# A change to a kernel

A Trainium2 kernel in Tile. Each change is traced through the code before it is run; then its result is given, and at the end why.

## The reference

~~~python
import numpy as np
import jax
import jax.numpy as jnp
def _softmax(x, axis=-1):
    return jax.nn.softmax(x, axis=axis)
def _gelu(x):
    return jax.nn.gelu(x, approximate=True)
def _silu(x):
    return jax.nn.silu(x)
def _sigmoid(x):
    return jax.nn.sigmoid(x)
def _layernorm(x, axis=-1, eps=1e-05):
    m = jnp.mean(x, axis=axis, keepdims=True)
    v = jnp.var(x, axis=axis, keepdims=True)
    return (x - m) / jnp.sqrt(v + eps)
def _scatter_add(tgt, idx, src, axis=0):
    return tgt.at[idx].add(src)
def _segment_sum(src, seg, n):
    return jax.ops.segment_sum(src, seg, n)
kernel_name = 'mk_seq_postln_d1_jaxref_r8_abd0ee'
def setup_inputs(seed: int=0):
    np.random.seed(seed)
    _w = jnp.asarray
    def _L0_attn_setup():
        import jax, jax.numpy as jnp
        import numpy as np
        MAX_WAVELENGTH = 10000.0
        NEG_INF = -1000000000.0
        def apply_rope(x):
            S, D = (x.shape[1], x.shape[-1])
            inv_freq = 1.0 / MAX_WAVELENGTH ** (jnp.arange(0, D, 2, dtype=jnp.float32) / D)
            t = jnp.arange(S, dtype=jnp.float32)[:, None] * inv_freq[None, :]
            emb = jnp.concatenate([t, t], axis=-1)
            cos = jnp.cos(emb)[None, :, None, :].astype(x.dtype)
            sin = jnp.sin(emb)[None, :, None, :].astype(x.dtype)
            x1, x2 = jnp.split(x, 2, axis=-1)
            rotated = jnp.concatenate([-x2, x1], axis=-1)
            return x * cos + rotated * sin
        key = jax.random.key(seed)
        k1, k2, k3 = jax.random.split(key, 3)
        B, S, dim = (2, 256, 128)
        x = jax.random.normal(k1, (B, S, dim), dtype=jnp.float32)
        w_qkv = jax.random.normal(k2, (dim, 3 * dim), dtype=jnp.float32) * dim ** (-0.5)
        w_proj = jax.random.normal(k3, (dim, dim), dtype=jnp.float32) * dim ** (-0.5)
        b_proj = jnp.zeros((dim,), dtype=jnp.float32)
        return {'x': x, 'w_qkv': w_qkv, 'w_proj': w_proj, 'b_proj': b_proj}
    _L0_attn_in = _L0_attn_setup()
    def _L0_ffn_setup():
        import jax, jax.numpy as jnp
        import numpy as np
        N_EMBD = 128
        NUM_EXPERTS = 8
        TOP_K = 2
        D_FF = 4 * N_EMBD
        B, S = (4, 256)
        key = jax.random.key(seed)
        ks = jax.random.split(key, 7)
        scale = lambda fan_in: 1.0 / np.sqrt(fan_in)
        x = jax.random.normal(ks[0], (B, S, N_EMBD), dtype=jnp.float32)
        W_router = jax.random.normal(ks[1], (N_EMBD, NUM_EXPERTS), dtype=jnp.float32) * scale(N_EMBD)
        b_router = jnp.zeros((NUM_EXPERTS,), dtype=jnp.float32)
        W1 = jax.random.normal(ks[2], (NUM_EXPERTS, N_EMBD, D_FF), dtype=jnp.float32) * scale(N_EMBD)
        b1 = jnp.zeros((NUM_EXPERTS, D_FF), dtype=jnp.float32)
        W2 = jax.random.normal(ks[3], (NUM_EXPERTS, D_FF, N_EMBD), dtype=jnp.float32) * scale(D_FF)
        b2 = jnpp = jnp.zeros((NUM_EXPERTS, N_EMBD), dtype=jnp.float32)
        return {'x': x, 'W_router': W_router, 'b_router': b_router, 'W1': W1, 'b1': b1, 'W2': W2, 'b2': b2}
    _L0_ffn_in = _L0_ffn_setup()
    _d = {'L0_attn_x': _L0_attn_in['x'], 'L0_attn_w_qkv': _L0_attn_in['w_qkv'], 'L0_attn_w_proj': _L0_attn_in['w_proj'], 'L0_attn_b_proj': _L0_attn_in['b_proj'], 'L0_ffn_W_router': _L0_ffn_in['W_router'], 'L0_ffn_b_router': _L0_ffn_in['b_router'], 'L0_ffn_W1': _L0_ffn_in['W1'], 'L0_ffn_b1': _L0_ffn_in['b1'], 'L0_ffn_W2': _L0_ffn_in['W2'], 'L0_ffn_b2': _L0_ffn_in['b2']}
    _x0 = _d['L0_attn_x']
    _d['L0_attn_x'] = jax.random.normal(jax.random.fold_in(jax.random.key(seed), 1), (16, 256, 128), dtype=_x0.dtype)
    del _x0
    return _d
def reference(L0_attn_x, L0_attn_w_qkv, L0_attn_w_proj, L0_attn_b_proj, L0_ffn_W_router, L0_ffn_b_router, L0_ffn_W1, L0_ffn_b1, L0_ffn_W2, L0_ffn_b2):
    def _L0_attn_ref(x, w_qkv, w_proj, b_proj):
        import jax, jax.numpy as jnp
        import numpy as np
        MAX_WAVELENGTH = 10000.0
        NEG_INF = -1000000000.0
        def apply_rope(x):
            S, D = (x.shape[1], x.shape[-1])
            inv_freq = 1.0 / MAX_WAVELENGTH ** (jnp.arange(0, D, 2, dtype=jnp.float32) / D)
            t = jnp.arange(S, dtype=jnp.float32)[:, None] * inv_freq[None, :]
            emb = jnp.concatenate([t, t], axis=-1)
            cos = jnp.cos(emb)[None, :, None, :].astype(x.dtype)
            sin = jnp.sin(emb)[None, :, None, :].astype(x.dtype)
            x1, x2 = jnp.split(x, 2, axis=-1)
            rotated = jnp.concatenate([-x2, x1], axis=-1)
            return x * cos + rotated * sin
        B, S, dim = x.shape
        heads = 16
        head_dim = dim // heads
        scale = head_dim ** (-0.5)
        qkv = x @ w_qkv
        qkv = qkv.reshape(B, S, 3, heads, head_dim)
        Q, K, V = (qkv[:, :, 0], qkv[:, :, 1], qkv[:, :, 2])
        Q = apply_rope(Q)
        K = apply_rope(K)
        attn = jnp.einsum('bqhd,bkhd->bhqk', Q, K) * scale
        causal = jnp.tril(jnp.ones((S, S), dtype=bool))[None, None]
        attn = jnp.where(causal, attn, jnp.asarray(NEG_INF, attn.dtype))
        attn = jax.nn.softmax(attn, axis=-1)
        out = jnp.einsum('bhqk,bkhd->bqhd', attn, V).reshape(B, S, dim)
        return out @ w_proj + b_proj
    def _L0_ffn_ref(x, W_router, b_router, W1, b1, W2, b2):
        import jax, jax.numpy as jnp
        import numpy as np
        N_EMBD = 128
        NUM_EXPERTS = 8
        TOP_K = 2
        D_FF = 4 * N_EMBD
        B, S = (4, 256)
        Bv, Sv, D = x.shape
        flat_x = x.reshape(-1, D)
        T = flat_x.shape[0]
        logits = flat_x @ W_router + b_router
        top_vals, top_idx = jax.lax.top_k(logits, TOP_K)
        neg_inf = jnp.full_like(logits, -jnp.inf)
        sparse_logits = neg_inf.at[jnp.arange(T)[:, None], top_idx].set(top_vals)
        router_weights = jax.nn.softmax(sparse_logits, axis=-1)
        final_output = jnp.zeros_like(flat_x)
        for e in range(NUM_EXPERTS):
            expert_mask = jnp.any(top_idx == e, axis=-1)
            h = jax.nn.relu(flat_x @ W1[e] + b1[e])
            y = h @ W2[e] + b2[e]
            w = router_weights[:, e] * expert_mask.astype(x.dtype)
            final_output = final_output + y * w[:, None]
        return final_output.reshape(Bv, Sv, D)
    x = L0_attn_x
    x = _layernorm(x + _L0_attn_ref(x, L0_attn_w_qkv, L0_attn_w_proj, L0_attn_b_proj), axis=-1)
    x = _layernorm(x + _L0_ffn_ref(x, L0_ffn_W_router, L0_ffn_b_router, L0_ffn_W1, L0_ffn_b1, L0_ffn_W2, L0_ffn_b2), axis=-1)
    return x
~~~

## The kernel

This version passes the check below.

~~~python
from contextlib import ExitStack
import numpy as np
import concourse.bass as bass
import concourse.tile as tile
from concourse import mybir
from concourse.bass import ts
from concourse.masks import make_identity
from concourse._compat import with_exitstack
F32 = mybir.dt.float32
AF = mybir.ActivationFunctionType
ALU = mybir.AluOpType
AX = mybir.AxisListType
PSUM = bass.MemoryType.PSUM
P = 128
HEADS = 16
HD = 8
GROUPS = 4
EPS = 1e-5
MASKED = -1e30
@with_exitstack
def kernel_body(
    ctx: ExitStack,
    tc: tile.TileContext,
    x: bass.AP,
    w_qkv: bass.AP,
    w_proj: bass.AP,
    b_proj: bass.AP,
    w_router: bass.AP,
    b_router: bass.AP,
    w1: bass.AP,
    b1: bass.AP,
    w2: bass.AP,
    b2: bass.AP,
    rope: bass.AP,
    rows: bass.AP,
    out: bass.AP,
):
    nc = tc.nc
    B, S, D = x.shape
    E, _, FF = w1.shape
    NT = S // P
    FC = FF // P
    BB = 2
    G = BB * NT
    TB = G * P
    x_t = x.rearrange("b (t p) d -> p (b t) d", p=P)
    out_t = out.rearrange("b (t p) d -> p (b t) d", p=P)
    const = ctx.enter_context(tc.tile_pool(name="const", bufs=1))
    p2 = ctx.enter_context(tc.tile_pool(name="p2", bufs=2))
    p3 = ctx.enter_context(tc.tile_pool(name="p3", bufs=3))
    p4 = ctx.enter_context(tc.tile_pool(name="p4", bufs=4))
    ps_sc = ctx.enter_context(tc.tile_pool(name="ps_sc", bufs=2, space=PSUM))
    ps_tr = ctx.enter_context(tc.tile_pool(name="ps_tr", bufs=1, space=PSUM))
    ps_av = ctx.enter_context(tc.tile_pool(name="ps_av", bufs=1, space=PSUM))
    ps_misc = ctx.enter_context(tc.tile_pool(name="ps_misc", bufs=1, space=PSUM))
    ps_h = ctx.enter_context(tc.tile_pool(name="ps_h", bufs=2, space=PSUM))
    ps_y = ctx.enter_context(tc.tile_pool(name="ps_y", bufs=1, space=PSUM))
    xs = [const.tile([P, NT, D], F32, tag=f"x{b}", name=f"x{b}") for b in range(B)]
    wqkv_sb = const.tile([P, 3, D], F32, name="wqkv_sb")
    rope_sb = const.tile([P, 2, 2, S], F32, name="rope_sb")
    rows_sb = const.tile([P, GROUPS], F32, name="rows_sb")
    wproj_sb = const.tile([P, D], F32, name="wproj_sb")
    bproj_sb = const.tile([P, D], F32, name="bproj_sb")
    wr_sb = const.tile([P, E], F32, name="wr_sb")
    br_sb = const.tile([P, E], F32, name="br_sb")
    b1_sb = const.tile([P, E, FC], F32, name="b1_sb")
    w1_sb = const.tile([P, E, FF], F32, name="w1_sb")
    w2_sb = const.tile([P, E, FC, D], F32, name="w2_sb")
    b2_sb = const.tile([G * E, G, D], F32, name="b2_sb")
    def load_x(b):
        nc.sync.dma_start(xs[b], x_t[:, b * NT : (b + 1) * NT, :])
    load_x(0)
    nc.scalar.dma_start(wqkv_sb, w_qkv.rearrange("d (s e) -> d s e", s=3))
    nc.sync.dma_start(rope_sb, rope.rearrange("p (a c s) -> p a c s", a=2, c=2))
    nc.scalar.dma_start(rows_sb, rows)
    nc.scalar.dma_start(wproj_sb, w_proj)
    nc.scalar.dma_start(
        bproj_sb, b_proj.rearrange("(o d) -> o d", o=1).to_broadcast([P, D])
    )
    load_x(1)
    nc.sync.dma_start(wr_sb, w_router)
    nc.sync.dma_start(
        br_sb, b_router.rearrange("(o e) -> o e", o=1).to_broadcast([P, E])
    )
    with nc.allow_non_contiguous_dma(reason="a bias per partition, once"):
        nc.sync.dma_start(b1_sb, b1.rearrange("e (c p) -> p e c", p=P))
    nc.gpsimd.memset(b2_sb, 0.0)
    for g in range(G):
        nc.sync.dma_start(b2_sb[g * E : (g + 1) * E, g, :], b2)
    for e in range(E):
        nc.sync.dma_start(w1_sb[:, e, :], w1[e])
        nc.sync.dma_start(w2_sb[:, e, :, :], w2[e].rearrange("(c p) d -> p c d", p=P))
        if e + 2 < B:
            load_x(e + 2)
    for b in range(E + 2, B):
        load_x(b)
    ident = const.tile([P, P], F32, name="ident")
    make_identity(nc, ident)
    causal = const.tile([P, 4, P], F32, name="causal")
    nc.gpsimd.memset(causal, 0.0)
    nc.gpsimd.affine_select(
        out=causal,
        in_=causal,
        compare_op=ALU.is_ge,
        fill=MASKED,
        base=0,
        pattern=[[0, 4], [-1, P]],
        channel_multiplier=1,
    )
    rank = const.tile([P, G, E], F32, name="rank")
    for e in range(E):
        nc.gpsimd.memset(rank[:, :, e : e + 1], float(E - e))
    neg_half = const.tile([P, G], F32, name="neg_half")
    nc.gpsimd.memset(neg_half, -0.5)
    wsw_sb = const.tile([P, 2, D], F32, name="wsw_sb")
    for s in range(2):
        src = wqkv_sb[:, s, :].rearrange("p (h t i) -> p h t i", t=2, i=HD // 2)
        dst = wsw_sb[:, s, :].rearrange("p (h t i) -> p h t i", t=2, i=HD // 2)
        for t in range(2):
            nc.vector.tensor_copy(dst[:, :, t, :], src[:, :, 1 - t, :])
    def normalize(dst, r, n, tag):
        mv = p4.tile([P, n, 2], F32, tag=f"mv{tag}", name="mv")
        for t in range(n):
            st = p4.tile([P, 6], F32, tag=f"st{tag}", name="st")
            nc.vector.bn_stats(st, r[:, t, :])
            nc.vector.bn_aggr(mv[:, t, :], st)
        rstd = p4.tile([P, n], F32, tag=f"rstd{tag}", name="rstd")
        nc.gpsimd.tensor_scalar(rstd, mv[:, :, 1], EPS, None, ALU.add)
        nc.gpsimd.tensor_tensor(rstd, rstd, neg_half[:, :n], ALU.pow)
        for t in range(n):
            nc.vector.tensor_scalar(
                dst[:, t, :],
                r[:, t, :],
                mv[:, t, 0:1],
                rstd[:, t : t + 1],
                ALU.subtract,
                ALU.mult,
            )
    def attention(b, x1):
        xt = xs[b]
        xb = p2.tile([P, NT, D], F32, tag="xb", name="xb")
        for t in range(NT):
            nc.gpsimd.tensor_tensor(xb[:, t, :], xt[:, t, :], bproj_sb, ALU.add)
        pst = ps_misc.tile([P, S], F32, tag="misc", name="ps_xT")
        for t in range(NT):
            nc.tensor.transpose(pst[:, ts(t, P)], xt[:, t, :], ident)
        xT = p2.tile([P, S], F32, tag="xT", name="xT")
        nc.scalar.copy(xT, pst)
        yield
        turned = []
        for s in range(2):
            psq = ps_misc.tile([P, 2, S], F32, tag="misc", name="ps_qk")
            nc.tensor.matmul(
                psq[:, 0, :], wqkv_sb[:, s, :], xT, start=True, stop=True
            )
            nc.tensor.matmul(psq[:, 1, :], wsw_sb[:, s, :], xT, start=True, stop=True)
            parts = p2.tile([P, 2, S], F32, tag="parts", name="parts")
            nc.vector.tensor_tensor(parts, psq, rope_sb[:, s, :, :], ALU.mult)
            qk = p2.tile([P, S], F32, tag=f"qk{s}", name="qk")
            nc.vector.tensor_tensor(qk, parts[:, 0, :], parts[:, 1, :], ALU.add)
            turned.append(qk)
            yield
        qT, kT = turned
        kTm = p2.tile([P, 4, S], F32, tag="kTm", name="kTm")
        for j in range(4):
            nc.vector.tensor_scalar(
                kTm[:, j, :], kT, rows_sb[:, j : j + 1], None, ALU.mult
            )
        vaug = p2.tile([P, NT, HEADS, HD + 1], F32, tag="vaug", name="vaug")
        nc.gpsimd.memset(vaug[:, :, :, HD : HD + 1], 1.0)
        psv = ps_misc.tile([P, NT, D], F32, tag="misc", name="ps_v")
        for t in range(NT):
            nc.tensor.matmul(
                psv[:, t, :], xT[:, ts(t, P)], wqkv_sb[:, 2, :], start=True, stop=True
            )
        for t in range(NT):
            nc.scalar.copy(
                vaug[:, t, :, 0:HD],
                psv[:, t, :].rearrange("p (h d) -> p h d", d=HD),
            )
        yield
        units = [(0, g, range(4)) for g in range(GROUPS)]
        units += [(1, g, range(jj, jj + 2)) for jj in (0, 2) for g in range(GROUPS)]
        probs, probsT, av = {}, {}, {}
        def scores(i):
            qi, g, js = units[i]
            nk = (qi + 1) * P
            rg = slice(32 * g, 32 * g + 32)
            ps = ps_sc.tile([P, len(js), nk], F32, tag="sc", name="ps_sc")
            nc.tensor.matmul(
                ps,
                qT[rg, ts(qi, P)],
                kTm[rg, js[0] : js[0] + len(js), 0:nk],
                start=True,
                stop=True,
            )
            diag = ps[:, :, qi * P : nk]
            nc.vector.tensor_tensor(diag, diag, causal[:, : len(js), :], ALU.add)
            nmax = p4.tile([P, 4], F32, tag="nmax", name="nmax")
            nc.vector.tensor_reduce(
                nmax[:, : len(js)], ps, AX.X, ALU.max, negate=True
            )
            pr = p3.tile([P, len(js), nk], F32, tag="pr", name="pr")
            for n in range(len(js)):
                nc.scalar.activation(
                    pr[:, n, :], ps[:, n, :], AF.Exp, bias=nmax[:, n : n + 1]
                )
            probs[i] = pr
        def turn(i):
            pr = probs.pop(i).rearrange("p j k -> p (j k)")
            ps = ps_tr.tile([P, 4, P], F32, tag="tr", name="ps_tr")
            for n in range(4):
                nc.tensor.transpose(ps[:, n, :], pr[:, ts(n, P)], ident)
            pT = p3.tile([P, 4, P], F32, tag="pT", name="pT")
            if i % 3 == 2:
                nc.scalar.copy(pT, ps)
            else:
                nc.vector.tensor_copy(pT, ps)
            probsT[i] = pT
        def weigh(i):
            qi, g, js = units[i]
            pT = probsT.pop(i)
            if qi not in av:
                av[qi] = ps_av.tile([P, HEADS, 16], F32, tag="av", name="ps_av")
            for n, j in enumerate(js):
                h = 4 * g + j
                for kt in range(qi + 1):
                    nc.tensor.matmul(
                        av[qi][:, h, 0 : HD + 1],
                        pT[:, n * (qi + 1) + kt, :],
                        vaug[:, kt, h, :],
                        start=(kt == 0),
                        stop=(kt == qi),
                    )
        def finish(qi):
            rec = p2.tile([P, HEADS, 1], F32, tag="rec", name="rec")
            nc.vector.reciprocal(rec, av[qi][:, :, HD : HD + 1])
            o = p2.tile([P, HEADS, HD], F32, tag="o", name="o")
            nc.vector.tensor_tensor(
                o, av[qi][:, :, 0:HD], rec.to_broadcast([P, HEADS, HD]), ALU.mult
            )
            yield
            pso = ps_misc.tile([P, P], F32, tag="misc", name="ps_oT")
            nc.tensor.transpose(pso, o.rearrange("p h d -> p (h d)"), ident)
            oT = p2.tile([P, P], F32, tag="oT", name="oT")
            nc.scalar.copy(oT, pso)
            yield
            psp = ps_misc.tile([P, D], F32, tag="misc", name="ps_proj")
            nc.tensor.matmul(psp, oT, wproj_sb, start=True, stop=True)
            r = p2.tile([P, 1, D], F32, tag="r", name="r")
            nc.vector.tensor_tensor(r[:, 0, :], psp, xb[:, qi, :], ALU.add)
            normalize(x1[:, qi : qi + 1, :], r, 1, "a")
            yield
        last = {u[0]: i for i, u in enumerate(units)}
        ending = []
        for i in range(len(units) + 3):
            if i < len(units):
                scores(i)
            if 2 <= i < len(units) + 2:
                turn(i - 2)
            if ending and next(ending[0], True):
                ending.pop(0)
            if i >= 3:
                weigh(i - 3)
                qi = units[i - 3][0]
                if last[qi] == i - 3:
                    ending.append(finish(qi))
                    next(ending[-1])
            yield
        for f in ending:
            for _ in f:
                yield
    def experts(blk, x1):
        psx = ps_misc.tile([P, TB], F32, tag="misc", name="ps_x1T")
        for g in range(G):
            nc.tensor.transpose(psx[:, ts(g, P)], x1[:, g, :], ident)
        x1T = p2.tile([P, TB], F32, tag="x1T", name="x1T")
        nc.scalar.copy(x1T, psx)
        yield
        psl = ps_misc.tile([P, G, E], F32, tag="misc", name="ps_lg")
        for g in range(G):
            nc.tensor.matmul(
                psl[:, g, :], x1T[:, ts(g, P)], wr_sb, start=True, stop=True
            )
        def small(name, last=E):
            return p2.tile([P, G, last], F32, tag=name, name=name)
        def wide(t):
            return t.to_broadcast([P, G, E])
        V = nc.vector
        lg = small("lg")
        for g in range(G):
            V.tensor_tensor(lg[:, g, :], psl[:, g, :], br_sb, ALU.add)
        def first_max(v, tag):
            m, key, k = small(f"m{tag}", 1), small(f"key{tag}"), small(f"k{tag}", 1)
            hot = small(f"hot{tag}")
            V.tensor_reduce(m, v, AX.X, ALU.max)
            V.tensor_tensor(key, v, wide(m), ALU.is_equal)
            V.tensor_tensor(key, key, rank, ALU.mult)
            V.tensor_reduce(k, key, AX.X, ALU.max)
            V.tensor_tensor(hot, key, wide(k), ALU.is_equal)
            return m, hot
        m1, hot1 = first_max(lg, "1")
        rest = small("rest")
        V.scalar_tensor_tensor(rest, hot1, -3e38, lg, ALU.mult, ALU.add)
        _, hot2 = first_max(rest, "2")
        V.tensor_tensor(hot1, hot1, hot2, ALU.add)
        ex = small("ex")
        V.tensor_tensor(ex, lg, wide(m1), ALU.subtract)
        nc.scalar.activation(ex, ex, AF.Exp)
        V.tensor_tensor(ex, ex, hot1, ALU.mult)
        total = small("total", 1)
        V.tensor_reduce(total, ex, AX.X, ALU.add)
        V.reciprocal(total, total)
        wt = small("wt")
        V.tensor_tensor(wt, ex, wide(total), ALU.mult)
        yield
        acc = p2.tile([P, G, D], F32, tag="acc", name="acc")
        psy = None
        def output_biases():
            psw = ps_misc.tile([G * E, P], F32, tag="misc", name="ps_wT")
            nc.tensor.matmul(
                psw, wt.rearrange("p g e -> p (g e)"), ident, start=True, stop=True
            )
            wT = p2.tile([G * E, P], F32, tag="wT", name="wT")
            nc.scalar.copy(wT, psw)
            yield
            psb = ps_misc.tile([P, G, D], F32, tag="misc", name="ps_b2")
            nc.tensor.matmul(psb, wT, b2_sb, start=True, stop=True)
            V.tensor_tensor(acc, psb, x1, ALU.add)
            yield
        biases = output_biases()
        hidden = {}
        for e in range(E + 1):
            if e < E:
                hT = p2.tile([P, FC, TB], F32, tag="hT", name="hT")
                hidden[e] = hT
            if e > 0:
                psy = ps_y.tile([P, G, D], F32, tag="y", name="ps_y")
            for c in range(max(FC, G)):
                if e < E and c < FC:
                    psh = ps_h.tile([P, TB], F32, tag="h", name="ps_h")
                    nc.tensor.matmul(
                        psh, w1_sb[:, e, ts(c, P)], x1T, start=True, stop=True
                    )
                    nc.scalar.activation(
                        hidden[e][:, c, :], psh, AF.Relu, bias=b1_sb[:, e, c : c + 1]
                    )
                if e == 0 and c > 0:
                    next(biases, None)
                if e > 0 and c < G:
                    for f in range(FC):
                        nc.tensor.matmul(
                            psy[:, c, :],
                            hidden[e - 1][:, f, ts(c, P)],
                            w2_sb[:, e - 1, f, :],
                            start=(f == 0),
                            stop=(f == FC - 1),
                        )
                yield
            if e > 0:
                for g in range(G):
                    V.scalar_tensor_tensor(
                        acc[:, g, :],
                        psy[:, g, :],
                        wt[:, g, e - 1 : e],
                        acc[:, g, :],
                        ALU.mult,
                        ALU.add,
                    )
        y = p2.tile([P, G, D], F32, tag="yout", name="yout")
        normalize(y, acc, G, "f")
        nc.sync.dma_start(out_t[:, blk * G : (blk + 1) * G, :], y)
        yield
    ATT_STEPS, FFN_STEPS = 44, 39
    before = None
    for blk in range(B // BB + 1):
        x1 = None
        attn = iter(())
        if blk < B // BB:
            x1 = p2.tile([P, G, D], F32, tag="x1", name="x1")
            def both(blk=blk, x1=x1):
                for n in range(BB):
                    yield from attention(blk * BB + n, x1[:, n * NT : (n + 1) * NT, :])
            attn = both()
        ffn = experts(blk - 1, before) if before is not None else iter(())
        owed = 0
        for _ in attn:
            owed += FFN_STEPS
            while owed >= ATT_STEPS:
                owed -= ATT_STEPS
                next(ffn, None)
        for _ in ffn:
            pass
        before = x1
_INS = [
    "L0_attn_x",
    "L0_attn_w_qkv",
    "L0_attn_w_proj",
    "L0_attn_b_proj",
    "L0_ffn_W_router",
    "L0_ffn_b_router",
    "L0_ffn_W1",
    "L0_ffn_b1",
    "L0_ffn_W2",
    "L0_ffn_b2",
]
_OUTS = [((16, 256, 128), "float32")]
def _rope(S):
    inv = (1.0 / np.float32(10000.0) ** (np.arange(0, HD, 2, dtype=np.float32) / HD)).astype(np.float32)
    t = np.arange(S, dtype=np.float32)[None, :] * np.concatenate([inv, inv])[:, None]
    sign = np.where(np.arange(HD) < HD // 2, -1.0, 1.0)[:, None]
    cos, sin = np.cos(t.astype(np.float64)), sign * np.sin(t.astype(np.float64))
    scale = HD**-0.5
    one = np.concatenate([cos * scale, sin * scale, cos, sin], axis=1)
    return np.tile(one, (HEADS, 1)).astype(np.float32)
def _rows():
    return (np.arange(P)[:, None] % 32 // HD == np.arange(4)[None, :]).astype(np.float32)
def kernel(**inputs):
    import concourse.bacc as _bacc
    from concourse.bass_utils import run_bass_kernel_spmd as _run
    nc = _bacc.Bacc("TRN2", target_bir_lowering=False, num_devices=1)
    given = {name: np.ascontiguousarray(inputs[name]) for name in _INS}
    given["rope"] = _rope(given["L0_attn_x"].shape[1])
    given["rows"] = _rows()
    arrays, args = {}, []
    for name, a in given.items():
        arrays[f"in_{name}_dram"] = a
        args.append(
            nc.dram_tensor(
                f"in_{name}_dram", a.shape, mybir.dt.from_np(a.dtype), kind="ExternalInput"
            ).ap()
        )
    for i, (shape, dtype) in enumerate(_OUTS):
        dt = mybir.dt.from_np(np.dtype(dtype))
        args.append(nc.dram_tensor(f"out_{i}_dram", shape, dt, kind="ExternalOutput").ap())
    with tile.TileContext(nc) as tc:
        kernel_body(tc, *args)
    r = _run(nc, [arrays], core_ids=[0])
    got = tuple(r.results[0][f"out_{i}_dram"] for i in range(len(_OUTS)))
    return got[0]
~~~

## The check

Each version is built for the chip and then run in the instruction-level simulator with its race detector on. The run must end, and the outputs must be finite and agree with the reference within bounds. A version can fail by a data race, a semaphore race, a deadlock, NaN or inf, wrong values, a read of memory that it has not written, or a refusal by the build. The simulator fills memory that was never written with NaN and refuses most reads of bytes that still belong to an earlier tile. Tile gives a tile its slot at its first write; tiles of one tag take their slots in the order in which the code first writes them, while other ready work may be reordered; a deadlock over slots is found when the kernel is built.

## Change 1, to the kernel above

~~~diff
--- before.py
+++ after.py
@@ -7,10 +7,13 @@
 from concourse.masks import make_identity
 from concourse._compat import with_exitstack
 F32 = mybir.dt.float32
+I32 = mybir.dt.int32
 AF = mybir.ActivationFunctionType
 ALU = mybir.AluOpType
 AX = mybir.AxisListType
 PSUM = bass.MemoryType.PSUM
+DRAM = bass.MemoryType.DRAM
+SP = mybir.EngineType.SP
 P = 128
 HEADS = 16
 HD = 8
@@ -36,25 +39,25 @@
     out: bass.AP,
 ):
     nc = tc.nc
+    V = nc.vector
     B, S, D = x.shape
     E, _, FF = w1.shape
     NT = S // P
     FC = FF // P
-    BB = 2
-    G = BB * NT
-    TB = G * P
+    ROUTED = [8, 8]
+    TG = max(ROUTED) * NT
     x_t = x.rearrange("b (t p) d -> p (b t) d", p=P)
     out_t = out.rearrange("b (t p) d -> p (b t) d", p=P)
     const = ctx.enter_context(tc.tile_pool(name="const", bufs=1))
     p2 = ctx.enter_context(tc.tile_pool(name="p2", bufs=2))
     p3 = ctx.enter_context(tc.tile_pool(name="p3", bufs=3))
     p4 = ctx.enter_context(tc.tile_pool(name="p4", bufs=4))
+    dram = ctx.enter_context(tc.tile_pool(name="dram", bufs=1, space=DRAM))
     ps_sc = ctx.enter_context(tc.tile_pool(name="ps_sc", bufs=2, space=PSUM))
     ps_tr = ctx.enter_context(tc.tile_pool(name="ps_tr", bufs=1, space=PSUM))
     ps_av = ctx.enter_context(tc.tile_pool(name="ps_av", bufs=1, space=PSUM))
     ps_misc = ctx.enter_context(tc.tile_pool(name="ps_misc", bufs=1, space=PSUM))
-    ps_h = ctx.enter_context(tc.tile_pool(name="ps_h", bufs=2, space=PSUM))
-    ps_y = ctx.enter_context(tc.tile_pool(name="ps_y", bufs=1, space=PSUM))
+    ps_f = ctx.enter_context(tc.tile_pool(name="ps_f", bufs=3, space=PSUM))
     xs = [const.tile([P, NT, D], F32, tag=f"x{b}", name=f"x{b}") for b in range(B)]
     wqkv_sb = const.tile([P, 3, D], F32, name="wqkv_sb")
     rope_sb = const.tile([P, 2, 2, S], F32, name="rope_sb")
@@ -64,9 +67,11 @@
     wr_sb = const.tile([P, E], F32, name="wr_sb")
     br_sb = const.tile([P, E], F32, name="br_sb")
     b1_sb = const.tile([P, E, FC], F32, name="b1_sb")
-    w1_sb = const.tile([P, E, FF], F32, name="w1_sb")
-    w2_sb = const.tile([P, E, FC, D], F32, name="w2_sb")
-    b2_sb = const.tile([G * E, G, D], F32, name="b2_sb")
+    b2_sb = const.tile([1, E, D], F32, name="b2_sb")
+    x1_sb = const.tile([P, B * NT, D], F32, name="x1_sb")
+    lg_sb = const.tile([P, B * NT, E], F32, name="lg_sb")
+    O2, OB, ON, WROW = FF, FF + FC * D, FF + FC * D + D, FF + FC * D + D + FC
+    pack = dram.tile([E, P, WROW], F32, name="pack")
     def load_x(b):
         nc.sync.dma_start(xs[b], x_t[:, b * NT : (b + 1) * NT, :])
     load_x(0)
@@ -84,18 +89,45 @@
     )
     with nc.allow_non_contiguous_dma(reason="a bias per partition, once"):
         nc.sync.dma_start(b1_sb, b1.rearrange("e (c p) -> p e c", p=P))
-    nc.gpsimd.memset(b2_sb, 0.0)
-    for g in range(G):
-        nc.sync.dma_start(b2_sb[g * E : (g + 1) * E, g, :], b2)
+    nc.sync.dma_start(b2_sb, b2.rearrange("(o e) d -> o e d", o=1))
+    for b in range(2, B):
+        load_x(b)
     for e in range(E):
-        nc.sync.dma_start(w1_sb[:, e, :], w1[e])
-        nc.sync.dma_start(w2_sb[:, e, :, :], w2[e].rearrange("(c p) d -> p c d", p=P))
-        if e + 2 < B:
-            load_x(e + 2)
-    for b in range(E + 2, B):
-        load_x(b)
+        nc.sync.dma_start(pack[e, :, 0:O2], w1[e])
+        nc.sync.dma_start(
+            pack[e, :, O2:OB].rearrange("p (c d) -> p c d", c=FC),
+            w2[e].rearrange("(c p) d -> p c d", p=P),
+        )
     ident = const.tile([P, P], F32, name="ident")
     make_identity(nc, ident)
+    ones = const.tile([P, P], F32, name="ones")
+    nc.gpsimd.memset(ones, 1.0)
+    before = const.tile([P, P], F32, name="before")
+    nc.gpsimd.affine_select(
+        out=before,
+        in_=ones,
+        compare_op=ALU.is_gt,
+        fill=0.0,
+        base=0,
+        pattern=[[1, P]],
+        channel_multiplier=-1,
+    )
+    rank = const.tile([P, TG, E], F32, name="rank")
+    for e in range(E):
+        nc.gpsimd.memset(rank[:, :, e : e + 1], float(E - e))
+    NB_MAX = TG * 2 + E - 1
+    first = const.tile([1, NB_MAX, E], F32, name="first")
+    nc.gpsimd.iota(
+        first,
+        pattern=[[P, NB_MAX], [0, E]],
+        base=0,
+        channel_multiplier=0,
+        allow_small_or_imprecise_dtypes=True,
+    )
+    zeros = const.tile([P, 1024], F32, name="zeros")
+    nc.gpsimd.memset(zeros, 0.0)
+    neg_half = const.tile([P, NT], F32, name="neg_half")
+    nc.gpsimd.memset(neg_half, -0.5)
     causal = const.tile([P, 4, P], F32, name="causal")
     nc.gpsimd.memset(causal, 0.0)
     nc.gpsimd.affine_select(
@@ -107,28 +139,42 @@
         pattern=[[0, 4], [-1, P]],
         channel_multiplier=1,
     )
-    rank = const.tile([P, G, E], F32, name="rank")
-    for e in range(E):
-        nc.gpsimd.memset(rank[:, :, e : e + 1], float(E - e))
-    neg_half = const.tile([P, G], F32, name="neg_half")
-    nc.gpsimd.memset(neg_half, -0.5)
     wsw_sb = const.tile([P, 2, D], F32, name="wsw_sb")
     for s in range(2):
         src = wqkv_sb[:, s, :].rearrange("p (h t i) -> p h t i", t=2, i=HD // 2)
         dst = wsw_sb[:, s, :].rearrange("p (h t i) -> p h t i", t=2, i=HD // 2)
         for t in range(2):
             nc.vector.tensor_copy(dst[:, :, t, :], src[:, :, 1 - t, :])
+    nb1 = const.tile([P, E, FC], F32, name="nb1")
+    nc.gpsimd.tensor_scalar(nb1, b1_sb, -1.0, None, ALU.mult)
+    nc.scalar.dma_start(pack[:, :, ON:WROW].rearrange("e p c -> p e c"), nb1)
+    def output_bias(e):
+        w2_sb = p2.tile([P, FC, D], F32, tag="w2", name="w2_sb")
+        nc.scalar.dma_start(w2_sb, w2[e].rearrange("(c p) d -> p c d", p=P))
+        ps = ps_f.tile([P, D], F32, tag="f", name="ps_b2")
+        for c in range(FC):
+            nc.tensor.matmul(
+                ps,
+                b1_sb[:, e, c : c + 1].to_broadcast([P, P]),
+                w2_sb[:, c, :],
+                start=(c == 0),
+                stop=False,
+            )
+        nc.tensor.matmul(ps, ones[0:1, :], b2_sb[0:1, e, :], start=False, stop=True)
+        bias = p2.tile([P, D], F32, tag="b2all", name="b2all")
+        nc.scalar.copy(bias, ps)
+        nc.scalar.dma_start(pack[e, :, OB:ON], bias)
     def normalize(dst, r, n, tag):
         mv = p4.tile([P, n, 2], F32, tag=f"mv{tag}", name="mv")
         for t in range(n):
             st = p4.tile([P, 6], F32, tag=f"st{tag}", name="st")
-            nc.vector.bn_stats(st, r[:, t, :])
-            nc.vector.bn_aggr(mv[:, t, :], st)
+            V.bn_stats(st, r[:, t, :])
+            V.bn_aggr(mv[:, t, :], st)
         rstd = p4.tile([P, n], F32, tag=f"rstd{tag}", name="rstd")
         nc.gpsimd.tensor_scalar(rstd, mv[:, :, 1], EPS, None, ALU.add)
         nc.gpsimd.tensor_tensor(rstd, rstd, neg_half[:, :n], ALU.pow)
         for t in range(n):
-            nc.vector.tensor_scalar(
+            V.tensor_scalar(
                 dst[:, t, :],
                 r[:, t, :],
                 mv[:, t, 0:1],
@@ -270,128 +316,246 @@
         for f in ending:
             for _ in f:
                 yield
-    def experts(blk, x1):
-        psx = ps_misc.tile([P, TB], F32, tag="misc", name="ps_x1T")
-        for g in range(G):
-            nc.tensor.transpose(psx[:, ts(g, P)], x1[:, g, :], ident)
-        x1T = p2.tile([P, TB], F32, tag="x1T", name="x1T")
+    def logits(b):
+        t0 = b * NT
+        psx = ps_misc.tile([P, S], F32, tag="misc", name="ps_x1T")
+        for t in range(NT):
+            nc.tensor.transpose(psx[:, ts(t, P)], x1_sb[:, t0 + t, :], ident)
+        x1T = p2.tile([P, S], F32, tag="x1T", name="x1T")
         nc.scalar.copy(x1T, psx)
         yield
-        psl = ps_misc.tile([P, G, E], F32, tag="misc", name="ps_lg")
-        for g in range(G):
+        psl = ps_misc.tile([P, NT, E], F32, tag="misc", name="ps_lg")
+        for t in range(NT):
             nc.tensor.matmul(
-                psl[:, g, :], x1T[:, ts(g, P)], wr_sb, start=True, stop=True
-            )
+                psl[:, t, :], x1T[:, ts(t, P)], wr_sb, start=True, stop=True
+            )
+        for t in range(NT):
+            V.tensor_tensor(lg_sb[:, t0 + t, :], psl[:, t, :], br_sb, ALU.add)
+        yield
+    class Routed:
+        def __init__(self, r, b0, n):
+            self.t0, self.T = b0 * NT, n * NT
+            self.NB = 2 * self.T + E - 1
+            self.name = f"g{r}"
+            self.rows = dram.tile([self.NB * P, D], F32, tag=f"rows{r}", name="rows")
+            self.back = dram.tile([self.NB * P, D], F32, tag=f"back{r}", name="back")
+            flat = self.rows.rearrange("(p n) d -> p (n d)", p=P)
+            for i in range(0, self.NB * D, 1024):
+                n = min(1024, self.NB * D - i)
+                nc.scalar.dma_start(flat[:, i : i + n], zeros[:, :n])
+            self.wt = const.tile([P, 2, self.T], F32, tag=f"wt{r}", name="wt")
+            self.dest = const.tile([P, 2, self.T], I32, tag=f"dest{r}", name="dest")
+            self.expert = const.tile([1, self.NB], I32, tag=f"expert{r}", name="expert")
+    def route(g):
+        T, t0 = g.T, g.t0
+        lg = lg_sb[:, t0 : t0 + T, :]
         def small(name, last=E):
-            return p2.tile([P, G, last], F32, tag=name, name=name)
+            return p2.tile([P, T, last], F32, tag=name, name=name)
         def wide(t):
-            return t.to_broadcast([P, G, E])
-        V = nc.vector
-        lg = small("lg")
-        for g in range(G):
-            V.tensor_tensor(lg[:, g, :], psl[:, g, :], br_sb, ALU.add)
+            return t.to_broadcast([P, T, E])
         def first_max(v, tag):
             m, key, k = small(f"m{tag}", 1), small(f"key{tag}"), small(f"k{tag}", 1)
             hot = small(f"hot{tag}")
             V.tensor_reduce(m, v, AX.X, ALU.max)
             V.tensor_tensor(key, v, wide(m), ALU.is_equal)
-            V.tensor_tensor(key, key, rank, ALU.mult)
+            V.tensor_tensor(key, key, rank[:, :T, :], ALU.mult)
             V.tensor_reduce(k, key, AX.X, ALU.max)
             V.tensor_tensor(hot, key, wide(k), ALU.is_equal)
             return m, hot
         m1, hot1 = first_max(lg, "1")
         rest = small("rest")
         V.scalar_tensor_tensor(rest, hot1, -3e38, lg, ALU.mult, ALU.add)
-        _, hot2 = first_max(rest, "2")
-        V.tensor_tensor(hot1, hot1, hot2, ALU.add)
-        ex = small("ex")
-        V.tensor_tensor(ex, lg, wide(m1), ALU.subtract)
-        nc.scalar.activation(ex, ex, AF.Exp)
-        V.tensor_tensor(ex, ex, hot1, ALU.mult)
-        total = small("total", 1)
-        V.tensor_reduce(total, ex, AX.X, ALU.add)
-        V.reciprocal(total, total)
-        wt = small("wt")
-        V.tensor_tensor(wt, ex, wide(total), ALU.mult)
-        yield
-        acc = p2.tile([P, G, D], F32, tag="acc", name="acc")
-        psy = None
-        def output_biases():
-            psw = ps_misc.tile([G * E, P], F32, tag="misc", name="ps_wT")
+        m2, hot2 = first_max(rest, "2")
+        hot = small("hot")
+        V.tensor_tensor(hot, hot1, hot2, ALU.add)
+        psc = ps_misc.tile([P, 2, T, E], F32, tag="misc", name="ps_count")
+        nc.tensor.matmul(psc[:, 0], before, hot, start=True, stop=True)
+        nc.tensor.matmul(psc[:, 1], ones, hot, start=True, stop=True)
+        runs = p2.tile([P, E, T + 1], F32, tag="runs", name="runs")
+        V.tensor_copy(runs[:, :, 0:T], psc[:, 1].rearrange("p t e -> p e t"))
+        total = p2.tile([P, E, 1], F32, tag="total", name="total")
+        V.tensor_reduce(total, runs[:, :, 0:T], AX.X, ALU.add)
+        fill = p2.tile([P, E, 1], I32, tag="fill", name="fill")
+        V.tensor_scalar(fill, total, -1.0, None, ALU.mult)
+        V.tensor_scalar(fill, fill, P - 1, None, ALU.bitwise_and)
+        V.tensor_copy(runs[:, :, T : T + 1], fill)
+        ends = p2.tile([P, E, T + 1], F32, tag="ends", name="ends")
+        flat = runs.rearrange("p e t -> p (e t)")
+        V.tensor_tensor_scan(
+            ends.rearrange("p e t -> p (e t)"),
+            ones[:, 0:1].to_broadcast([P, E * (T + 1)]),
+            flat,
+            0.0,
+            ALU.mult,
+            ALU.add,
+        )
+        less = p2.tile([1, g.NB, E], F32, tag="less", name="less")
+        V.tensor_tensor(
+            less,
+            first[:, : g.NB, :],
+            ends[0:1, :, T : T + 1].rearrange("p e o -> p o e").to_broadcast([1, g.NB, E]),
+            ALU.is_ge,
+        )
+        which = p2.tile([1, g.NB, 1], F32, tag="which", name="which")
+        V.tensor_reduce(which, less, AX.X, ALU.add)
+        V.tensor_scalar(
+            g.expert.rearrange("p (n o) -> p n o", o=1), which, float(E - 1), None, ALU.min
+        )
+        V.tensor_tensor(ends, ends, runs, ALU.subtract)
+        place = small("place")
+        V.tensor_tensor(
+            place, psc[:, 0], ends[:, :, 0:T].rearrange("p e t -> p t e"), ALU.add
+        )
+        for k, h in enumerate((hot1, hot2)):
+            V.tensor_tensor(h, h, place, ALU.mult)
+            with nc.allow_low_precision(reason="whole numbers"):
+                V.tensor_reduce(
+                    g.dest[:, k, :].rearrange("p (t o) -> p t o", o=1), h, AX.X, ALU.add
+                )
+        yield
+        d = small("d", 1)
+        V.tensor_tensor(d, m2, m1, ALU.subtract)
+        nc.scalar.activation(d, d, AF.Exp)
+        s = small("s", 1)
+        V.tensor_scalar(s, d, 1.0, None, ALU.add)
+        w0 = g.wt[:, 0, :].rearrange("p (t o) -> p t o", o=1)
+        V.reciprocal(w0, s)
+        V.tensor_tensor(g.wt[:, 1, :].rearrange("p (t o) -> p t o", o=1), d, w0, ALU.mult)
+        yield
+        for t in range(T):
+            for k in range(2):
+                put = nc.gpsimd.indirect_dma_start(
+                    out=g.rows[:, :],
+                    out_offset=bass.IndirectOffsetOnAxis(
+                        ap=g.dest[:, k, t : t + 1], axis=0
+                    ),
+                    in_=x1_sb[:, t0 + t, :],
+                    in_offset=None,
+                    bounds_check=g.NB * P - 1,
+                    oob_is_err=False,
+                )
+                tc.declare_no_dep(put.ins, group=f"put{g.name}", reason="rows of their own")
+                tc.add_to_no_dep_group(f"put{g.name}", put.ins)
+            yield
+    def block(g, j):
+        e = nc.values_load(
+            g.expert[0:1, j : j + 1],
+            engines=[SP],
+            min_val=0,
+            max_val=E - 1,
+            skip_runtime_bounds_check_because="it is a sum of E comparisons, at most E - 1",
+        )
+        w = p3.tile([P, WROW], F32, tag="w", name="w")
+        nc.sync.dma_start(w, pack[bass.ds(e, 1), :, :].rearrange("o p f -> (o p) f"))
+        rows_in = p3.tile([P, D], F32, tag="rows_in", name="rows_in")
+        nc.sync.dma_start(rows_in, g.rows[ts(j, P), :])
+        yield
+        pst = ps_f.tile([P, P], F32, tag="f", name="ps_rT")
+        nc.tensor.transpose(pst, rows_in, ident)
+        rT = p3.tile([P, P], F32, tag="rT", name="rT")
+        nc.scalar.copy(rT, pst)
+        yield
+        psh = ps_f.tile([P, FC, P], F32, tag="f", name="ps_h")
+        for c in range(FC):
+            nc.tensor.matmul(psh[:, c, :], w[:, ts(c, P)], rT, start=True, stop=True)
+            if c % 2:
+                yield
+        hT = p3.tile([P, FC, P], F32, tag="hT", name="hT")
+        V.tensor_tensor(
+            hT,
+            psh,
+            w[:, ON:WROW].rearrange("p (c o) -> p c o", o=1).to_broadcast([P, FC, P]),
+            ALU.max,
+        )
+        yield
+        psy = ps_f.tile([P, D], F32, tag="f", name="ps_y")
+        for c in range(FC):
             nc.tensor.matmul(
-                psw, wt.rearrange("p g e -> p (g e)"), ident, start=True, stop=True
-            )
-            wT = p2.tile([G * E, P], F32, tag="wT", name="wT")
-            nc.scalar.copy(wT, psw)
-            yield
-            psb = ps_misc.tile([P, G, D], F32, tag="misc", name="ps_b2")
-            nc.tensor.matmul(psb, wT, b2_sb, start=True, stop=True)
-            V.tensor_tensor(acc, psb, x1, ALU.add)
-            yield
-        biases = output_biases()
-        hidden = {}
-        for e in range(E + 1):
-            if e < E:
-                hT = p2.tile([P, FC, TB], F32, tag="hT", name="hT")
-                hidden[e] = hT
-            if e > 0:
-                psy = ps_y.tile([P, G, D], F32, tag="y", name="ps_y")
-            for c in range(max(FC, G)):
-                if e < E and c < FC:
-                    psh = ps_h.tile([P, TB], F32, tag="h", name="ps_h")
-                    nc.tensor.matmul(
-                        psh, w1_sb[:, e, ts(c, P)], x1T, start=True, stop=True
+                psy,
+                hT[:, c, :],
+                w[:, O2 + c * D : O2 + (c + 1) * D],
+                start=(c == 0),
+                stop=(c == FC - 1),
+            )
+            if c % 2:
+                yield
+        y = p3.tile([P, D], F32, tag="y", name="y")
+        V.tensor_tensor(y, psy, w[:, OB:ON], ALU.add)
+        nc.scalar.dma_start(g.back[ts(j, P), :], y)
+        yield
+    def combine(g):
+        for b in range(g.T // NT):
+            acc = p3.tile([P, NT, D], F32, tag="acc", name="acc")
+            for n in range(NT):
+                t = b * NT + n
+                for k in range(2):
+                    yk = p4.tile([P, D], F32, tag=f"yk{k}", name="yk")
+                    nc.gpsimd.indirect_dma_start(
+                        out=yk,
+                        out_offset=None,
+                        in_=g.back[:, :],
+                        in_offset=bass.IndirectOffsetOnAxis(
+                            ap=g.dest[:, k, t : t + 1], axis=0
+                        ),
+                        bounds_check=g.NB * P - 1,
+                        oob_is_err=False,
                     )
-                    nc.scalar.activation(
-                        hidden[e][:, c, :], psh, AF.Relu, bias=b1_sb[:, e, c : c + 1]
-                    )
-                if e == 0 and c > 0:
-                    next(biases, None)
-                if e > 0 and c < G:
-                    for f in range(FC):
-                        nc.tensor.matmul(
-                            psy[:, c, :],
-                            hidden[e - 1][:, f, ts(c, P)],
-                            w2_sb[:, e - 1, f, :],
-                            start=(f == 0),
-                            stop=(f == FC - 1),
-                        )
-                yield
-            if e > 0:
-                for g in range(G):
                     V.scalar_tensor_tensor(
-                        acc[:, g, :],
-                        psy[:, g, :],
-                        wt[:, g, e - 1 : e],
-                        acc[:, g, :],
+                        acc[:, n, :],
+                        yk,
+                        g.wt[:, k, t : t + 1],
+                        acc[:, n, :] if k else x1_sb[:, g.t0 + t, :],
                         ALU.mult,
                         ALU.add,
                     )
-        y = p2.tile([P, G, D], F32, tag="yout", name="yout")
-        normalize(y, acc, G, "f")
-        nc.sync.dma_start(out_t[:, blk * G : (blk + 1) * G, :], y)
-        yield
-    ATT_STEPS, FFN_STEPS = 44, 39
-    before = None
-    for blk in range(B // BB + 1):
-        x1 = None
-        attn = iter(())
-        if blk < B // BB:
-            x1 = p2.tile([P, G, D], F32, tag="x1", name="x1")
-            def both(blk=blk, x1=x1):
-                for n in range(BB):
-                    yield from attention(blk * BB + n, x1[:, n * NT : (n + 1) * NT, :])
-            attn = both()
-        ffn = experts(blk - 1, before) if before is not None else iter(())
+                yield
+            y = p3.tile([P, NT, D], F32, tag="yout", name="yout")
+            normalize(y, acc, NT, "f")
+            t = g.t0 + b * NT
+            nc.scalar.dma_start(out_t[:, t : t + NT, :], y)
+            yield
+    def chain(*parts):
+        for p in parts:
+            yield from p
+    def interleave(a, a_steps, b, b_steps):
         owed = 0
-        for _ in attn:
-            owed += FFN_STEPS
-            while owed >= ATT_STEPS:
-                owed -= ATT_STEPS
-                next(ffn, None)
-        for _ in ffn:
+        for _ in a:
+            owed += b_steps
+            while owed >= a_steps:
+                owed -= a_steps
+                next(b, None)
+        return b
+    ATT_STEPS = 24
+    FFN_STEPS = 9
+    groups, b0 = [], 0
+    for r, n in enumerate(ROUTED):
+        groups.append(Routed(r, b0, n))
+        b0 += n
+    biases = (output_bias(e) for e in range(E))
+    pending = iter(())
+    for g in groups:
+        n, first_b = g.T // NT, g.t0 // NT
+        attn = chain(
+            *(chain(attention(b, x1_sb[:, b * NT : (b + 1) * NT, :]), logits(b)) for b in range(first_b, first_b + n))
+        )
+        if g.t0 == 0:
+            for i, _ in enumerate(attn):
+                if i % (2 * ATT_STEPS // E * 2) == 0:
+                    next(biases, None)
+            for _ in biases:
+                pass
+        else:
+            p = groups[0]
+            left = interleave(attn, n * ATT_STEPS, pending, (p.NB - 6) * FFN_STEPS)
+            pending = left
+        for _ in route(g):
+            next(pending, None)
+            next(pending, None)
+        for _ in pending:
             pass
-        before = x1
+        pending = chain(*(block(g, j) for j in range(g.NB)), combine(g))
+    for _ in pending:
+        pass
 _INS = [
     "L0_attn_x",
     "L0_attn_w_qkv",
~~~

### Trace

**1. Inventory, in diff order.**
- Header: `I32`, `DRAM`, `SP`; `V` moves up; `BB/G/TB` go; `ROUTED = [8, 8]`, `TG = 16`.
- Pools: `dram` is added; `ps_h` (2) and `ps_y` (1) become `ps_f` (3).
- Constants: `w1_sb`/`w2_sb` go; `b2_sb` becomes `[1, E, D]`; `x1_sb`, `lg_sb` and DRAM `pack [8,128,WROW]` are new.
- Loads: all of x, then w1/w2 copied DRAM to DRAM into `pack`.
- New constants: `ones`, `before`, `rank`, `first`, `zeros`, `neg_half`, `nb1`.
- `output_bias(e)` writes `pack[e, :, OB:ON]`.
- `logits`, `Routed`, `route`, `block`, `combine` replace `experts`; a new driver follows.

**2. PSUM.** Banks: sc 2, tr 1, av 1, misc 1, f 3, total 8. The largest `f` tile is `[P, FC, P]` = 4·128·4 = 2048 B, one bank. `ps_count` is 2·16·8·4 = 1024 B. All eight banks are used and none is exceeded.

**3. SBUF.** Per partition, const holds 16 KiB of x, 16 KiB of `x1_sb`, and about 23 KiB more. p2 is about 2·20 KiB. p3 includes `w` at 1156·4 = 4624 B; with pr, pT, hT and the rest it is about 14 KiB times 3. The total is near 145 KiB, far under the roughly 208 KiB usable on trn2.

**4. Is every byte of `pack` written before `block` reads it?** WROW = 512+512+128+4 = 1156. Columns 0:512 come from w1, 512:1024 from w2, 1024:1152 from `output_bias`, 1152:1156 from `nb1`. `biases` is a generator expression over a plain function, so each `next` runs one call. Group 0 takes one at i = 0, 12, 24 and so on, and `for _ in biases: pass` drains the rest. The first `block` generator is created and advanced only after that. The four column ranges are disjoint, and all go through the tracked tile `pack`.

**5. Relu algebra.** `hT = max(psh, -b1)` equals relu(psh+b1) − b1. The missing b1·W2 comes from `output_bias`: the stationary operand is `b1_sb[:, e, c]` broadcast over 128 columns, giving every output row the sum over ff; the K=1 matmul `ones[0:1, :]`, `b2_sb[0:1, e, :]` adds b2. Start is set only at c = 0, so the five matmuls are one group. `V.tensor_tensor(y, psy, w[:, OB:ON])` adds it. The sum is exact in algebra, and has only one PSUM input per instruction.

**6. Counting.** `before` keeps 1 where f − p > 0, so `before.T @ hot` counts partitions k < m. `ones.T @ hot` gives tile totals. Both start in one bank; the second clears bits, not data, as the Trainium skill's PSUM page states, and neither accumulates further. `runs` is (e, t) with slot T as filler: −total & 127. For total 500, −500 & 127 = 12, and 512 is a multiple of 128. For total 512 the filler is 0. The immediate is the integer `P - 1` on an int32 tile; how the builder encodes it is not printed. The raw-bit case of the Trainium skill's DVE operands page is exact if it is encoded as an integer.

**7. Scan and places.** The state is 1·state + run, an inclusive sum over 8·17 = 136 entries. `less` reads `ends` at slot T before `ends - runs` overwrites it in place. The difference is the exclusive start, and `place` adds the within-tile count. Two tokens with one expert differ in tile or partition, so places are unique. The two choices of a token differ in expert since `rest` pushes the first to −3e38. Values are at most 4992, exact in fp32.

**8. Block count.** 4096 assignments plus at most 8·127 filler is 5112, floor by 128 gives 39 = 2·16+8−1 = `NB`. Block j picks the number of ends ≤ 128j: j = 0 with ends[0] = 512 gives 0; j = 4 gives 1; tail blocks give 8, cut to 7 by `min`. `first` has 39 rows, matching. The index is within `pack`.

**9. Are filler rows unwritten?** `flat` is [128, 4992]; the loop writes 0, 1024, 2048, 3072, then 4096 with 896 columns. `n` is overwritten there after `self.T` used it, and is not read afterwards. All 4992 rows are zeroed, so filler computes finite output. `back` is stored for j = 0..38, covering every gather.

**10. Order of the scatters.** The skill orders DMAs only by completion semaphores. `put` names all of `g.rows`; `declare_no_dep` drops edges only among group members. Could put 1 race the zero fill? Its edges to the fill are outside the group. Could a block's read miss an earlier put? That rests on whether the tracker keeps every group member as writer; that code is not printed. Writes among the 32 puts go to distinct rows by step 7, so the missing edges touch no shared byte. Each put has no repeated index, as the DMA page requires. This remains the one access not closed by a printed line.

**11. Scalar load and dynamic read.** `values_load` reads int32 `g.expert` on SP, the same engine as the `w` DMA using it. There are 78 such loads; if many are hoisted, registers stay live, and the allocator is not shown. `(o p)` with o = 1 merges legally.

**12. `block` layout.** `w[:, ts(c, P)]` is [d, ff], `rT` is [d, row], giving [ff, row]. Then `hT[:, c, :]` with W2 chunk [ff, D] gives [row, D]. `psh` has four single groups; `psy` has one group with start at c = 0 and nothing else in its bank.

**13. Slots and driver.** Blocks run one after another through `chain`; each `f` tile is consumed before three later ones are needed. `psc` in the single misc bank is fully read before the first yield of `route`. `attn` is about 184 steps and advances `pending` about 284 of 336; `route` takes 36 more, and the rest drains. `combine` uses p3/p4 tags of its own, and `neg_half[:, :2]` is wide enough. No slot cycle appears.

**14. Weights and combine.** w0 = 1/(1+exp(m2−m1)) and w1 = d·w0, the two-entry softmax. k = 0 starts from `x1_sb`, k = 1 from `acc`, so `acc` is written before it is read. The output slice is `t0 + 2b`, two tiles each, covering 32.

**15. Weighing.** No certain fault was found. The riskiest access is the read `g.rows[ts(j, P), :]` after 32 mutually unordered scatters; `tc.declare_no_dep(..., group=...)` limits the waiver to the puts, and unique `g.dest` closes their overlap. Residual risk is a race reported there, then a builder refusal around registers or the integer immediate. The forecast is a pass.

Verdict before the run: it passes the check (chance of passing: 70 in 100).

### Result

The version passed the check. It also gave the right result on a Trainium2 chip.

## Why change 1 passed

A near version produced NaN or inf:

~~~text
NonfiniteError: rows_188 has 8320 nan elements, 50.78125%
~~~

From that version to this one:

~~~diff
--- before.py
+++ after.py
@@ -125,4 +125,6 @@
         allow_small_or_imprecise_dtypes=True,
     )
+    zeros = const.tile([P, 1024], F32, name="zeros")
+    nc.gpsimd.memset(zeros, 0.0)
     neg_half = const.tile([P, NT], F32, name="neg_half")
     nc.gpsimd.memset(neg_half, -0.5)
@@ -338,4 +340,8 @@
             self.rows = dram.tile([self.NB * P, D], F32, tag=f"rows{r}", name="rows")
             self.back = dram.tile([self.NB * P, D], F32, tag=f"back{r}", name="back")
+            flat = self.rows.rearrange("(p n) d -> p (n d)", p=P)
+            for i in range(0, self.NB * D, 1024):
+                n = min(1024, self.NB * D - i)
+                nc.scalar.dma_start(flat[:, i : i + n], zeros[:, :n])
             self.wt = const.tile([P, 2, self.T], F32, tag=f"wt{r}", name="wt")
             self.dest = const.tile([P, 2, self.T], I32, tag=f"dest{r}", name="dest")
~~~

It could most easily have broken in the padding rows. `route` rounds each expert's run up to 128 rows, so the scatters write 4096 of the 4992 rows in `g.rows`, while `block` reads all 39 tiles through `g.rows[ts(j, P), :]`. The added loop over `flat` writes `zeros` into columns 0 to 4991 of 128 lines, which is every row, before any scatter.

The near version lacks exactly `zeros` and that loop. Its message counts 8320 NaN elements at 50.78125%, so 16384 elements were examined: one 128 by 128 block in which 65 rows were never written. The name `rows_188` fits the `rows` tile, likely at a block's load. Padding results are never gathered, since `g.dest` names only real places, but the check also refuses NaN on the way.

The deciding rule comes from the check's statement and the message: memory never written holds NaN, and padding counts once it is read. The expert choice for each block is held by 39 = 2·16 + 8 − 1 blocks and `float(E - 1)` with `ALU.min`. The unordered scatters touch distinct rows because `place` is unique per assignment.

The trace in hindsight. Step 9 decided it: it asked whether filler rows are unwritten and closed the question with the loop over `flat`, which is the near version's fault. Step 15 ranked the grouped scatters above it as the riskiest access.

One loose number: step 3 says p2 is "about 2·20 KiB"; the printed tiles add to about 23,100 B per slot, nearer 2·22.6 KiB, and space stays ample. Step 1 lists `rank` and `neg_half` among the new constants, but the kernel before the change already had both, in other shapes. The figures 184, 284, 336 and 4992 recount.

Steps 6, 10 and 11 rested on unprinted builder behaviour: the immediate `P - 1`, the no-dependency group, and registers for 78 loads. The pass settles all three for the build and simulator; the chip's right result agrees, though one run does not prove an ordering.

To carry over. When a change packs rows into padded blocks and reads whole blocks, check that the padding rows are written before the first read, even if nothing later uses their results.
